# A change to a kernel

A Trainium2 kernel in raw Bass. Each change is traced through the code before it is run; then its result is given, and at the end why.

## The inputs

The reference program's inputs, by name, type and shape:

~~~text
L0_attn_hidden_states: float32 [16, 256, 256]
L0_attn_Wr: float32 [2048, 256]
L0_attn_Wk: float32 [2048, 256]
L0_attn_Wv: float32 [2048, 256]
L0_attn_Wo: float32 [256, 2048]
L0_attn_time_decay: float32 [16, 128]
L0_attn_time_first: float32 [16, 128]
L0_attn_time_mix_k: float32 [1, 1, 256]
L0_attn_time_mix_v: float32 [1, 1, 256]
L0_attn_time_mix_r: float32 [1, 1, 256]
L0_ffn_wq_gate: int32 [704, 256]
L0_ffn_s_gate: float32 [704]
L0_ffn_wq_up: int32 [704, 256]
L0_ffn_s_up: float32 [704]
L0_ffn_wq_down: int32 [256, 704]
L0_ffn_s_down: float32 [256]
L1_attn_w_qa: float32 [192, 256]
L1_attn_q_a_ln_w: float32 [192]
L1_attn_w_qb: float32 [3072, 192]
L1_attn_w_kva: float32 [128, 256]
L1_attn_kv_a_ln_w: float32 [64]
L1_attn_w_kvb: float32 [4096, 64]
L1_attn_w_o: float32 [256, 2048]
L1_ffn_router_w: float32 [32, 256]
L1_ffn_e_bias: float32 [32]
L1_ffn_W_gate: float32 [32, 256, 128]
L1_ffn_W_up: float32 [32, 256, 128]
L1_ffn_W_down: float32 [32, 128, 256]
L1_ffn_shared_gate: float32 [256, 256]
L1_ffn_shared_up: float32 [256, 256]
L1_ffn_shared_down: float32 [256, 256]
~~~

## The kernel

This version passes the check below. Parts that the changes do not touch are left out, as marked.

~~~python
import numpy as np
import concourse.bass as bass
from concourse import mybir
from contextlib import ExitStack
F32 = mybir.dt.float32
F32R = mybir.dt.float32r
BF16 = mybir.dt.bfloat16
U32 = mybir.dt.uint32
I32 = mybir.dt.int32
ALU = mybir.AluOpType
ACT = mybir.ActivationFunctionType
AX = mybir.AxisListType
P = 128
D = 256
KD = D // P
SEQ = 256
TOKENS = 16 * SEQ
BLK = 512
BS = BLK // SEQ
BT = BLK // P
NB = TOKENS // BLK
# ... lines 22 to 27 left out
        body(blk, first=False, last=False)
# ... lines 29 to 41 left out
def wait_first(eng, sem, value, passed):
    eng.wait_ge(sem, value)
    eng.sem_inc(passed, 1)
# ... lines 45 to 52 left out
    def sb(self, name, shape, dt=F32):
        return self.ctx.enter_context(self.nc.sbuf_tensor(f"{self.phase}_{name}", shape, dt))
    def ps(self, name):
        return self.ctx.enter_context(self.nc.psum_tensor(f"{self.phase}_{name}", [P, 512], F32))
    def sem(self, name):
        self.sems.append(self.nc.alloc_semaphore(name=f"{self.phase}_{name}"))
        return self.sems[-1]
def rows(dram, blk):
    return dram[bass.ds(blk * BLK, BLK), :].rearrange("(j p) d -> p j d", p=P)
# ... lines 62 to 89 left out
        consts_in = s.sem("consts_in")
        passed = s.sem("passed")
# ... lines 92 to 171 left out
            def rsqrt(blk):
                pool.wait_ge(var_done, blk + 1)
                nc.gpsimd.tensor_tensor(rstd[:, :], var_eps[:, :], minus_half[:, :], ALU.pow)\
                    .then_inc(rstd_done, 1)
# ... lines 176 to 392 left out
def ffn_phase(nc, ident_dram, wq_gate_up, wq_down, s_gate_up, s_down, x1, x2):
    with ExitStack() as ctx:
        s = Scope(nc, ctx, "ffn")
        ident = s.sb("ident", [P, P])
# ... lines 397 to 404 left out
        x_rows = s.sb("x_rows", [P, BT, D])
# ... lines 406 to 410 left out
        y_rows = s.sb("y_rows", [P, BT, D])
# ... lines 412 to 421 left out
        consts_in = s.sem("consts_in")
        passed = s.sem("passed")
        rows_in = s.sem("rows_in")
# ... lines 425 to 486 left out
        def _(act):
# ... lines 488 to 511 left out
            def body(blk, first, last, par):
                for j in range(HC):
# ... lines 514 to 516 left out
                    nc.scalar.activation(gate[:, j % 2, :], hid_ps[j % 2][0][:, :], ACT.Silu,
                                         scale=scale_hid[:, 0, j:j + 1]).then_inc(gate_done, 1)
# ... lines 519 to 525 left out
        def _(dve):
# ... lines 527 to 614 left out
        def _(pe):
# ... lines 616 to 680 left out
QLR = 192
QP = QLR // 2
KVL = 64
DN = 128
DR = 64
# ... lines 686 to 701 left out
def turns_before(seq, i, split_only=False):
    def counts(t, of):
# ... lines 704 to 711 left out
def attention_phase(nc, ident_dram, w_lat, w_heads, w_pe, ln_q, ln_kv, rope_q, rope_k, mask_dram, x2, x3):
    with ExitStack() as ctx:
# ... lines 714 to 716 left out
        ident = s.sb("ident", [P, P])
# ... lines 718 to 727 left out
        x_rows = s.sb("x_rows", [P, 2, D])
# ... lines 729 to 750 left out
        y_rows = s.sb("y_rows", [P, 2, D])
# ... lines 752 to 762 left out
        consts_in = s.sem("consts_in")
        passed = s.sem("passed")
        pe_in = s.sem("pe_in")
        raw_in = [s.sem("raw_in0"), s.sem("raw_in1")]
        rows_in = s.sem("rows_in")
# ... lines 768 to 808 left out
        CONSTS = 16 * 7
        def exists(seq):
            return not isinstance(seq, int) or 0 <= seq < NSEQ
        def late(seq):
            return not isinstance(seq, int) or seq > 0
# ... lines 814 to 840 left out
        def _(sp):
# ... lines 842 to 846 left out
            sp.dma_start(rq[:, :, :, :], rope_q).then_inc(consts_in, 16)
            sp.dma_start(rk[:, :, :, :], rope_k).then_inc(consts_in, 16)
# ... lines 849 to 851 left out
            sp.dma_start(x_rows[:, :, :], seq_rows(x2, 0)).then_inc(rows_in, 16)
# ... lines 853 to 858 left out
            sp.dma_start(x_rows[:, :, :], seq_rows(x2, 1)).then_inc(rows_in, 16)
            def store(seq):
                sp.wait_ge(normed, seq + 1)
                sp.dma_start(seq_rows(x3, seq), x_out[:, :, :]).then_inc(stored, 16)
            def slot(seq, par, v):
                if v == 0 and exists(seq + 2):
# ... lines 865 to 868 left out
                    sp.dma_start(x_rows[:, :, :], seq_rows(x2, seq + 2)).then_inc(rows_in, 16)
# ... lines 870 to 879 left out
        def _(pool):
            nc.gpsimd.memset(minus_half[:, :], -0.5).then_inc(half_set, 1)
            pool.wait_ge(half_set, 1)
            def latent_rstd(n):
                wait_first(pool, squared, n + 1, passed)
# ... lines 885 to 891 left out
            def rope_sum(n, tile, c):
                pool.wait_ge(q_turned, n + 1)
                nc.gpsimd.tensor_tensor(
                    q_rows[:, tile, 8 * c:8 * c + 8, KVL:KVL + DR],
                    q_cos[:, c, :].rearrange("p (h d) -> p h d", d=DR),
                    q_sin[:, c, :].rearrange("p (h d) -> p h d", d=DR), ALU.add).then_inc(q_pe_done, 1)
            def scale_probs(m, v):
                _, heads, keys = heads_of(v)
                pool.wait_ge(inv_done, m + 1)
                unit = probs[:, v % 3, :].rearrange("p (h k) -> p h k", k=keys)
                nc.gpsimd.tensor_tensor(
                    unit, unit,
                    row_inv[:, v % 3, 0:len(heads)].rearrange("p (h a) -> p h a", a=1)
                    .to_broadcast([P, len(heads), keys]), ALU.mult).then_inc(p_scaled, 1)
# ... lines 906 to 918 left out
            def slot(seq, par, v):
                of, _, v1 = unit_before(seq, v, 1)
# ... lines 921 to 940 left out
        def _(act):
            act.wait_ge(consts_in, CONSTS)
            nc.scalar.activation(wl_part[0][:, :, :], wl_raw[:, :, :], ACT.Copy).then_inc(wl_high, 1)
            act.wait_ge(pe_in, 16)
            for k in range(2):
                nc.scalar.activation(wq_part[0][0:QP, k, HEADS * KVL:],
                                     q_rows[0:QP, 1, 8 * k:8 * k + 8, :].rearrange("p h c -> p (h c)"),
                                     ACT.Copy).then_inc(wpe_high, 1)
# ... lines 949 to 955 left out
            def split_turn(kind, index, filled, seq, par):
                act.wait_ge(turn_filled, filled)
                if kind == "x":
                    out, src, scale = xt_part[0][:, :, :], turn_ps[:, :].rearrange("p (k t) -> p k t", k=KD), 1.0
                elif kind == "k":
                    out, src, scale = k_part[0][:, 1 - par, :], turn_ps[:, 0:SEQ], -1.0
                elif kind in ("q0", "q1"):
                    tile = int(kind[1])
                    out, src, scale = q_part[0][:, tile, index * 512:(index + 1) * 512], turn_ps[:, :], 1.0
# ... lines 965 to 969 left out
                else:
                    nc.scalar.activation(out, src, ACT.Copy, scale=scale).then_inc(turn_high, 1)
            def squares_of(n, ps=proj_ps):
# ... lines 973 to 978 left out
                nc.scalar.activation(squares[:, QLR:], ps[:, QLR:QLR + KVL], ACT.Square,
                                     scale=float(KVL) ** -0.5, accum_out=mean_sq[:, 1:2]).then_inc(squared, 1)
            def q_abs(n, tile, c, ps=proj_ps):
                act.wait_ge(q_ready, n + 1)
                nc.scalar.activation(q_rows[:, tile, 8 * c:8 * c + 8, 0:KVL],
                                     ps[:, :].rearrange("p (h c) -> p h c", c=KVL), ACT.Copy,
                                     scale=float(DN + DR) ** -0.5).then_inc(q_abs_done, 1)
# ... lines 986 to 1008 left out
            def probs_high(m, v):
                act.wait_ge(p_turned, m + 1)
                wait_reuse(act, summed, m, 2)
                nc.scalar.activation(p_part[0][:, v % 2, :], pt_ps[v % 2][:, :], ACT.Copy).then_inc(p_high, 1)
# ... lines 1013 to 1033 left out
            def slot(seq, par, v):
                of, _, v2 = unit_before(seq, v, 2)
                if exists(of):
                    probs_high(SLOTS * of + v2, v2)
                of, _, v4 = unit_before(seq, v, 4)
# ... lines 1039 to 1066 left out
        def _(dve):
            dve.wait_ge(consts_in, CONSTS)
# ... lines 1069 to 1087 left out
            def split_turn(kind, index, high, seq, par):
# ... lines 1089 to 1095 left out
                elif kind == "k":
                    nc.vector.scalar_tensor_tensor(k_part[1][:, 1 - par, :], turn_ps[:, 0:SEQ], -1.0,
                                                   k_part[0][:, 1 - par, :].bitcast(F32),
                                                   ALU.mult, ALU.subtract).then_inc(turn_read, 1)
# ... lines 1100 to 1108 left out
            def latent(n, t, ps=proj_ps):
# ... lines 1110 to 1114 left out
                at = QLR + KVL
# ... lines 1116 to 1125 left out
            def values_low(seq, par):
                dve.wait_ge(v_high, seq + 1)
                for b in range(2):
                    half = slice(b * KVL, (b + 1) * KVL)
# ... lines 1130 to 1132 left out
            def q_turn(n, ready, tile, c, ps=proj_ps):
# ... lines 1134 to 1139 left out
                for a in range(2):
                    half = slice(a * (DR // 2), (a + 1) * (DR // 2))
# ... lines 1142 to 1145 left out
            def mask_scores(seq, v):
# ... lines 1147 to 1149 left out
                wait_first(dve, scored, m + 1, passed)
# ... lines 1151 to 1172 left out
            def add_residual(seq, tile, filled):
# ... lines 1174 to 1180 left out
                nc.vector.bn_stats(stats[:, tile, :], y_rows[:, tile, :]).then_inc(turn_read, 1)
            def layer_norm(seq, read):
                wait_first(dve, turn_read, read, passed)
# ... lines 1184 to 1217 left out
            def slot(seq, par, v):
                mask_scores(seq, v)
                of, _, v1 = unit_before(seq, v, 1)
                if exists(of):
                    invert_sums(SLOTS * of + v1, v1)
                of, _, v2 = unit_before(seq, v, 2)
                if exists(of):
                    probs_low(SLOTS * of + v2, v2)
                of, _, v4 = unit_before(seq, v, 4)
# ... lines 1227 to 1265 left out
        def _(pe):
            pe.wait_ge(consts_in, CONSTS)
# ... lines 1268 to 1270 left out
            def transpose_x(turn, seq):
                pe.wait_ge(rows_in, 16 * (seq + 1))
# ... lines 1273 to 1346 left out
            def weighted_sums(seq, par, v):
# ... lines 1348 to 1352 left out
                j, at = (v, 0) if v < 4 else ((v - 4) // 2, v % 2 * SEQ)
# ... lines 1354 to 1365 left out
            def multiply(g):
# ... lines 1367 to 1369 left out
                for i in range(HG):
# ... lines 1371 to 1375 left out
                    at = (i % 2) * KVL
# ... lines 1377 to 1409 left out
            def slot(seq, par, v):
                of, _, v2 = unit_before(seq, v, 2)
# ... lines 1412 to 1444 left out
            def sums(seq, par, v):
# ... lines 1446 to 1448 left out
            def turn(seq, par, i, kind, index):
                at = turns_before(seq, i)
# ... lines 1451 to 1472 left out
E = 32
TOPK = 4
NG = 8
GE = E // NG
TOPG = 3
I = 128
SI = 256
SC = SI // P
CAP = -(-5 * TOKENS // (4 * E))
CH2 = CAP // 2
SLOTROWS = E * CAP
ROUTE_SCALE = 2.5
TILES = TOKENS // P
RING = 4
# ... lines 1487 to 1495 stand in the diff
            return [s.sb(name + "_high", shape, F32R), s.sb(name + "_low", shape, F32R)]
        ident = s.sb("ident", [P, P])
        counts = s.sb("counts", [P, E])
        bias = s.sb("bias", [P, BT, E])
# ... lines 1500 to 1512 stand in the diff
        choice = s.sb("choice", [P, BT, E])
        pair_max = s.sb("pair_max", [P, BT * NG, 2])
        pair_min = s.sb("pair_min", [P, BT * NG, 2])
        top1 = s.sb("top1", [P, BT * NG])
        low1 = s.sb("low1", [P, BT * NG])
        high2 = s.sb("high2", [P, BT * NG])
        top2 = s.sb("top2", [P, BT * NG])
# ... lines 1520 to 1560 stand in the diff
        var_eps = s.sb("var_eps", [P, 2, 2])
        rstd = s.sb("rstd", [P, 2, 2])
        xt_ps = [s.ps("xt0"), s.ps("xt1")]
        hid_ps = [[s.ps("gate0"), s.ps("up0")], [s.ps("gate1"), s.ps("up1")]]
        route_ps = s.ps("route")
        place_ps = s.ps("place")
        consts_in = s.sem("consts_in")
        passed = s.sem("passed")
        slots_zeroed = s.sem("slots_zeroed")
# ... lines 1570 to 1572 left out
        rows_in = [s.sem("rows_in0"), s.sem("rows_in1")]
# ... lines 1574 to 1579 left out
        chain = s.sem("router_chain")
        member_done = s.sem("member_done")
        places_done = s.sem("places_done")
        places_read = s.sem("places_read")
        slots_done = s.sem("slots_done")
        scattered = [s.sem("scattered0"), s.sem("scattered1")]
# ... lines 1586 to 1593 left out
        raw_in = [s.sem(f"raw_in{r}") for r in range(RING)]
# ... lines 1595 to 1598 left out
        slots_in = [s.sem(f"slots_in{r}") for r in range(RING)]
        e_turned = s.sem("e_turned")
# ... lines 1601 to 1603 left out
        e_up_ready = s.sem("e_up_ready")
        e_gate_done = s.sem("e_gate_done")
        e_hidden_done = s.sem("e_hidden_done")
        eh_high = s.sem("eh_high_done")
# ... lines 1608 to 1624 stand in the diff
        def over(eng, count, body):
            body(0)
            with eng.Fori(1, count - 1) as i:
                body(i)
            body(count - 1)
        def blocks(eng, body):
            def pair(i):
# ... lines 1632 to 1634 left out
        def rings(eng, count, body):
            def ring(i):
                for r in range(RING):
                    body(RING * i + r, i, r)
            over(eng, count // RING, ring)
        def ring_of(i, r, ahead):
            i = i + (r + ahead) // RING
            r = (r + ahead) % RING
            return RING * i + r, i, r
        def is_expert(e):
            return not isinstance(e, int) or 0 <= e < E
        def second(n):
            return not isinstance(n, int) or n >= 2
        def slot_rows(dram, e):
            return dram[bass.ds(e * CAP, CAP), :].rearrange("(a p) d -> p a d", p=CH2)
        block = ctx.enter_context(nc.Block())
        @block.sync
        def _(sp):
            sp.dma_start(xt_rows[:, :, :], rows(x3, 0)).then_inc(xt_in, 16)
            sp.dma_start(ident[:, :], ident_dram).then_inc(consts_in, 16)
            sp.dma_start(counts[:, :], counts_dram).then_inc(consts_in, 16)
# ... lines 1656 to 1662 stand in the diff
                if not (isinstance(e, int) and e < RING):
                    sp.wait_ge(in_low, e - RING + 1)
                    sp.wait_ge(down_low, e - RING + 1)
                sp.dma_start(w_raw[:, r, :], w_experts[bass.ds(e, 1), :, :].rearrange("a p c -> (a p) c"))\
                    .then_inc(raw_in[r], 16)
            def load(blk, i, par):
                if late(blk):
                    sp.wait_ge(transposed, blk)
                    sp.dma_start(xt_rows[:, :, :], rows(x3, blk)).then_inc(xt_in, 16)
# ... lines 1672 to 1690 stand in the diff
                sp.wait_ge(scattered[par], 16 * BT * TOPK * (NB // 2))
            for e in range(RING):
                load_slots(e, 0, e)
# ... lines 1694 to 1708 stand in the diff
        @block.gpsimd
# ... lines 1710 to 1716 stand in the diff
                for j in range(BT):
                    for k in range(TOPK):
                        nc.gpsimd.indirect_dma_start(
                            slots_dram,
                            bass.IndirectOffsetOnAxis(slot_now[:, par, j * TOPK + k:j * TOPK + k + 1], 0),
# ... lines 1722 to 1752 stand in the diff
            nc.scalar.activation(ws_part[0][:, :, :, :], ws_raw[:, :, :, :], ACT.Copy)
            nc.scalar.activation(wr_part[0][:, :, :], wr_raw[:, :, :], ACT.Copy).then_inc(ws_high, 1)
            def x_high(blk):
                act.wait_ge(transposed, blk + 1)
                if late(blk):
                    act.wait_ge(up_ready, SC * blk)
                for k in range(KD):
                    nc.scalar.activation(xt_part[0][:, k, :], hid_ps[k][0][:, :], ACT.Copy).then_inc(xt_high, 1)
            def scores(blk):
                act.wait_ge(logits_done, blk + 1)
                if late(blk):
                    act.wait_ge(places_read, blk)
# ... lines 1765 to 1768 left out
            def tokens(blk, i, par):
# ... lines 1770 to 1776 left out
                for c in range(SC):
# ... lines 1778 to 1780 left out
                    nc.scalar.activation(h_part[0][:, c, :], hidden[:, c, :], ACT.Copy).then_inc(h_high, 1)
# ... lines 1782 to 1784 left out
            def expert_in(e, i, r):
# ... lines 1786 to 1790 left out
                act.wait_ge(e_turned, e + 1)
                nc.scalar.activation(e_part[0][:, r % 2, :, :],
                                     xt_ps[r % 2][:, 0:KD * CAP].rearrange("p (k c) -> p k c", c=CAP),
                                     ACT.Copy).then_inc(e_high, 1)
            def expert_hidden(e, par, r):
# ... lines 1796 to 1800 left out
                if second(e):
                    act.wait_ge(y_ready, e - 1)
                nc.scalar.activation(w_part[0][:, par, EIN:], w_raw[:, r, EIN:], ACT.Copy).then_inc(down_high, 1)
                act.wait_ge(e_hidden_done, e + 1)
                nc.scalar.activation(eh_part[0][:, par, :], e_hidden[:, par, :], ACT.Copy).then_inc(eh_high, 1)
# ... lines 1806 to 1814 stand in the diff
                    expert_in(*ring_of(i, r, 1))
                expert_hidden(e, r % 2, r)
                if late(e):
                    expert_out(*ring_of(i, r, -1))
            rings(act, E, experts)
            expert_out(E - 1, E // RING - 1, RING - 1)
        @block.vector
        def _(dve):
            dve.wait_ge(consts_in, CONSTS)
# ... lines 1824 to 1832 left out
            def router(blk, i, par):
                base = ROUTER_LINKS * blk
                links = [0]
                def link(instruction):
                    links[0] += 1
                    instruction.then_inc(chain, 1)
                    wait_first(dve, chain, base + links[0], passed)
# ... lines 1840 to 1849 left out
                link(v.tensor_tensor(group_sum[:, :, :].rearrange("p t g -> p (t g)"), top1[:, :], top2[:, :],
                                     ALU.add))
                for j in range(BT):
                    last = v.max(best[:, j, :], group_sum[:, j, :])
                link(last)
# ... lines 1855 to 1869 stand in the diff
                                     .to_broadcast([P, BT * NG, GE]), ALU.mult))
                link(v.tensor_scalar(choice[:, :, :], choice[:, :, :], 0.0, None, ALU.add))
                for j in range(BT):
                    last = v.max(best[:, j, :], choice[:, j, :])
                link(last)
# ... lines 1875 to 1936 stand in the diff
                dve.wait_ge(rows_in[par], 16 * (i + 1))
                for h in range(2):
# ... lines 1939 to 1945 stand in the diff
                nc.vector.tensor_tensor(xt_part[1][:, k, :], hid_ps[k][0][:, :],
                                        xt_part[0][:, k, :].bitcast(F32), ALU.subtract).then_inc(xt_low, 1)
            def shared_hidden(blk):
# ... lines 1949 to 1961 left out
            def tokens(blk, i, par):
# ... lines 1963 to 1973 left out
            def expert_hidden(e, par, r):
# ... lines 1975 to 1978 left out
                nc.vector.tensor_tensor(e_hidden[:, par, :], hid_ps[par][1][:, 0:CAP], e_gate[:, par, :],
                                        ALU.mult).then_inc(e_hidden_done, 1)
# ... lines 1981 to 1987 left out
            def experts(e, i, r):
                if is_expert(e + 1):
                    expert_in(*ring_of(i, r, 1))
# ... lines 1991 to 2007 stand in the diff
                if second(n):
                    dve.wait_ge(normed, n - 1)
                wait_first(dve, added, 2 * n + 2, passed)
# ... lines 2011 to 2018 left out
            def apply_norm(n, i, r):
# ... lines 2020 to 2022 left out
                for t in range(2):
                    row = total[:, bass.ds(2 * n + t, 1), :].rearrange("p a d -> p (a d)")
# ... lines 2025 to 2030 left out
        def _(pe):
            pe.wait_ge(consts_in, CONSTS)
# ... lines 2033 to 2056 left out
            def tokens(blk, _, par):
# ... lines 2058 to 2072 left out
                pe.wait_ge(member_done, blk + 1)
                pe.wait_ge(score_done, blk + 1)
                if late(blk):
                    pe.wait_ge(places_read, blk)
# ... lines 2077 to 2091 left out
                            last = nc.tensor.matmul(xt_ps[j // 2][:, (j % 2) * D:(j % 2 + 1) * D],
                                                    h_part[hp][:, c, j * P:(j + 1) * P], ws_part[wp][:, 2, c, :],
                                                    start=(c == 0 and i == 0), stop=(c == SC - 1 and i == 2))
                last.then_inc(shared_done, 1)
# ... lines 2096 to 2102 stand in the diff
                    for a in range(2):
                        at = k * CAP + a * CH2
                        last = nc.tensor.transpose(xt_ps[r % 2][:, at:at + CH2],
                                                   e_rows[:, r, a, k * P:(k + 1) * P], ident[0:CH2, 0:CH2])
                last.then_inc(e_turned, 1)
# ... lines 2108 to 2120 left out
            def expert_out(e, i, r):
                pe.wait_ge(eh_low, e + 1)
                pe.wait_ge(down_low, e + 1)
                if late(e):
                    pe.wait_ge(y_copied, e)
# ... lines 2126 to 2132 left out
            def experts(e, i, r):
# ... lines 2134 to 2136 left out
                if late(e):
                    expert_out(*ring_of(i, r, -1))
            rings(pe, E, experts)
            expert_out(E - 1, E // RING - 1, RING - 1)
def rwkv_attention_moe_program(nc, a, out):
# ... lines 2142 to 2155 stand in the diff
    cos = np.cos(np.concatenate([angle, angle], 1))
    sin = np.sin(np.concatenate([-angle, angle], 1))
    rope = np.stack([cos, sin]).reshape(2, 2, P, DR).transpose(2, 0, 1, 3).astype(np.float32)
    later = np.triu(np.ones((P, P), np.float32), 1)
    return {
        "ident": np.eye(P, dtype=np.float32),
        "rope_k": rope,
        "rope_q": rope * np.float32((DN + DR) ** -0.5),
# ... lines 2164 to 2170 stand in the diff
    def by_chunk(w):
        return w.reshape(CH, P, KD, P).transpose(0, 3, 2, 1).reshape(CH, P, D)
    def by_part(w):
        return w.reshape(KD, P, -1).transpose(1, 0, 2)
    qb = t["L1_attn_w_qb"].reshape(HEADS, DN + DR, QLR)
# ... lines 2176 to 2218 left out
~~~

## The check

Each version is built for the chip and then run in the instruction-level simulator with its race detector on. The run must end, and the outputs must be finite and agree with the reference within bounds. A version can fail by a data race, a semaphore race, a deadlock, NaN or inf, wrong values, a read of memory that it has not written, or a refusal by the build. The simulator fills memory that was never written with NaN and refuses most reads of bytes that still belong to an earlier tile.

## Change 1, to the kernel above

~~~diff
--- before.py
+++ after.py
@@ -1487,9 +1487,13 @@
 EIN = 2 * KD * I
 EW = EIN + D
 PAST_END = 65536.0
-ROUTER_LINKS = 29
-def moe_phase(nc, ident_dram, router_w, e_bias, counts_dram, earlier_dram, w_experts, w_shared, zero_rows,
-              x3, slots_dram, y_dram, out):
+ROUTER_LINKS = 23
+ROW = D + E + 1
+IDCOL = D + E
+SUMS = 2
+SUMROWS = TOKENS + P
+def moe_phase(nc, ident_dram, router_w, e_bias, counts_dram, earlier_dram, tokens_dram, w_experts, w_shared,
+              empty_rows, x3, slots_dram, sums_dram, out):
     with ExitStack() as ctx:
         s = Scope(nc, ctx, "moe")
         def both(name, shape):
@@ -1500,13 +1504,14 @@
         earlier = s.sb("earlier", [P, P], BF16)
         ones = s.sb("ones", [P, P], BF16)
         earlier_f = s.sb("earlier_f", [P, P])
-        zeros = s.sb("zeros", [P, D])
+        empty = s.sb("empty", [P, ROW])
+        token_f = s.sb("token_f", [P, BT])
         ws_raw = s.sb("ws_raw", [P, 3, KD, SI])
         ws_part = both("ws", [P, 3, KD, SI])
         wr_raw = s.sb("wr_raw", [P, KD, E])
         wr_part = both("wr", [P, KD, E])
         x_out = s.sb("x_out", [P, 2, 2, D])
-        x_rows = s.sb("x_rows", [P, 2, BT, D])
+        x_rows = s.sb("x_rows", [P, 2, BT, ROW])
         xt_rows = s.sb("xt_rows", [P, BT, D])
         xt_part = both("xt", [P, KD, BLK])
         score = s.sb("score", [P, BT, E])
@@ -1520,41 +1525,37 @@
         group_sum = s.sb("group_sum", [P, BT, NG])
         best = s.sb("best", [P, BT, 8])
         best_at = s.sb("best_at", [P, BT, 8], U32)
-        group_at = s.sb("group_at", [P, BT, 8])
-        expert_at = s.sb("expert_at", [P, BT, 8])
-        in_group = s.sb("in_group", [P, TOPG, BT, NG])
+        in_group = s.sb("in_group", [P, BT, TOPG, NG])
         group_mask = s.sb("group_mask", [P, BT, NG])
-        chosen = s.sb("chosen", [P, TOPK, BT, E])
-        picked = s.sb("picked", [P, TOPK, BT, E])
-        pair_sum = s.sb("pair_sum", [P, 2, BT, E])
+        chosen = s.sb("chosen", [P, BT, TOPK, E])
+        pair_sum = s.sb("pair_sum", [P, BT, 2, E])
         member = s.sb("member", [P, BT, E], BF16)
         pair_member = s.sb("pair_member", [P, 2, E])
         block_member = s.sb("block_member", [P, E])
         members = s.sb("members", [P, E], BF16)
         members_f = s.sb("members_f", [P, E])
-        weight_k = s.sb("weight_k", [P, BT, TOPK])
-        place_k = s.sb("place_k", [P, BT, TOPK])
+        member_score = s.sb("member_score", [P, BT, E])
         weight_sum = s.sb("weight_sum", [P, BT])
         weight_inv = s.sb("weight_inv", [P, BT])
+        place_e = s.sb("place_e", [P, BT, TOPK, E])
+        place_k = s.sb("place_k", [P, BT, TOPK])
         full = s.sb("full", [P, BT, TOPK])
         slot_f = s.sb("slot_f", [P, BT, TOPK])
         slot_now = s.sb("slot_now", [P, 2, BT * TOPK], U32)
-        slot_at = s.sb("slot_at", [P, TILES, TOPK], U32)
-        gather_now = s.sb("gather_now", [P, RING, 2 * TOPK], U32)
-        weight = s.sb("weight", [P, TILES * TOPK])
         gate = s.sb("gate", [P, 2, BLK])
         hidden = s.sb("hidden", [P, 2, BLK])
         h_part = both("h", [P, 2, BLK])
         total = s.sb("total", [P, TILES, D])
         w_raw = s.sb("w_raw", [P, RING, EW])
         w_part = both("w", [P, 2, EW])
-        e_rows = s.sb("e_rows", [CH2, RING, 2, D])
+        e_rows = s.sb("e_rows", [CH2, RING, 2, ROW])
+        e_weight = s.sb("e_weight", [CH2, RING, 2, 1])
         e_part = both("e", [P, 2, KD, CAP])
         e_gate = s.sb("e_gate", [P, 2, CAP])
         e_hidden = s.sb("e_hidden", [P, 2, CAP])
         eh_part = both("eh", [P, 2, CAP])
         y_rows = s.sb("y_rows", [CH2, RING, 2, D])
-        y_in = s.sb("y_in", [P, RING, 2, TOPK, D])
+        y_in = s.sb("y_in", [P, RING, SUMS, 2, D])
         stats = s.sb("stats", [P, 2, 2, 6])
         moments = s.sb("moments", [P, 2, 2, 2])
         minus_half = s.sb("minus_half", [P, 2])
@@ -1608,17 +1609,16 @@
         eh_low = s.sem("eh_low_done")
         y_ready = s.sem("y_ready")
         y_copied = s.sem("y_copied")
-        y_stored = [s.sem(f"y_stored{r}") for r in range(RING)]
-        y_cleared = s.sem("y_cleared")
-        gather_set = s.sem("gather_set")
-        gathered = [s.sem(f"gathered{r}") for r in range(RING)]
+        y_added = [s.sem(f"y_added{r}") for r in range(RING)]
+        sums_in = [s.sem(f"sums_in{r}") for r in range(RING)]
         added = s.sem("added")
+        sums_zeroed = s.sem("sums_zeroed")
         stats_done = s.sem("stats_done")
         var_done = s.sem("var_done")
         rstd_done = s.sem("rstd_done")
         normed = s.sem("normed")
         stored = [s.sem("stored0"), s.sem("stored1")]
-        CONSTS = 16 * (4 + BT + 2)
+        CONSTS = 16 * (5 + BT + 2)
         PAIRS = TILES // 2
         def late(n):
             return not isinstance(n, int) or n > 0
@@ -1656,7 +1656,8 @@
             sp.dma_start(earlier_f[:, :], earlier_dram).then_inc(consts_in, 16)
             sp.dma_start(ws_raw[:, :, :, :].rearrange("p a k c -> p (a k c)"), w_shared).then_inc(consts_in, 16)
             sp.dma_start(wr_raw[:, :, :], router_w.rearrange("(k p) e -> p k e", p=P)).then_inc(consts_in, 16)
-            sp.dma_start(zeros[:, :], zero_rows).then_inc(consts_in, 16)
+            sp.dma_start(empty[:, :], empty_rows).then_inc(consts_in, 16)
+            sp.dma_start(token_f[:, :], tokens_dram).then_inc(consts_in, 16)
             for j in range(BT):
                 sp.dma_start(bias[:, j, :], e_bias.partition_broadcast(P)).then_inc(consts_in, 16)
             def load_w(e, i, r):
@@ -1672,19 +1673,28 @@
                 if second(blk):
                     wait_first(sp, total_done, blk - 1, passed)
                     wait_first(sp, scattered[par], 16 * BT * TOPK * i, passed)
-                sp.dma_start(x_rows[:, par, :, :], rows(x3, blk)).then_inc(rows_in[par], 16)
+                sp.dma_start(x_rows[:, par, :, 0:D], rows(x3, blk)).then_inc(rows_in[par], 16)
                 if isinstance(blk, int) and blk == 0:
                     sp.wait_ge(consts_in, CONSTS)
-                    for a in range(SLOTROWS // P):
-                        sp.dma_start(slots_dram[a * P:(a + 1) * P, :], zeros[:, :]).then_inc(slots_zeroed, 16)
+                    half = SLOTROWS // CH2 // 2
+                    for a in range(2):
+                        sp.dma_start(slots_dram[a * half * CH2:(a + 1) * half * CH2, :]
+                                     .rearrange("(b p) d -> p b d", p=CH2),
+                                     empty[0:CH2, :].rearrange("p (a d) -> p a d", a=1)
+                                     .to_broadcast([CH2, half, ROW])).then_inc(slots_zeroed, 16)
+                    for a in range(SUMS):
+                        sp.dma_start(sums_dram[a].rearrange("(b p) d -> p b d", p=P),
+                                     empty[:, 0:D].rearrange("p (a d) -> p a d", a=1)
+                                     .to_broadcast([P, SUMROWS // P, D])).then_inc(sums_zeroed, 16)
             blocks(sp, load)
             def load_slots(e, i, r):
                 if not (isinstance(e, int) and e < RING):
-                    sp.wait_ge(e_turned, e - RING + 1)
+                    wait_first(sp, e_turned, e - RING + 1, passed)
+                    wait_first(sp, y_added[r], 32 * i, passed)
                 sp.dma_start(e_rows[:, r, :, :], slot_rows(slots_dram, e)).then_inc(slots_in[r], 16)
-            def store_y(e, i, r):
-                sp.wait_ge(y_copied, e + 1)
-                sp.dma_start(slot_rows(y_dram, e), y_rows[:, r, :, :]).then_inc(y_stored[r], 16)
+                sp.dma_start(e_weight[:, r, :, :], slot_rows(slots_dram, e)[:, :, bass.ds(e + D, 1)],
+                             allow_slow_non_contiguous=True)\
+                    .then_inc(slots_in[r], 16)
             for e in range(RING):
                 load_w(e, 0, e)
             for par in range(2):
@@ -1694,15 +1704,26 @@
             def experts(e, i, r):
                 if is_expert(e + RING):
                     load_w(e + RING, i + 1, r)
-                    load_slots(e + RING, i + 1, r)
-                if late(e):
-                    store_y(*ring_of(i, r, -1))
+                if is_expert(e - 1 + RING) and late(e):
+                    before, i1, r1 = ring_of(i, r, -1)
+                    load_slots(before + RING, i1 + 1, r1)
             rings(sp, E, experts)
-            store_y(E - 1, E // RING - 1, RING - 1)
+            def load_sums(n, i, r):
+                if not (isinstance(n, int) and n < RING):
+                    sp.wait_ge(added, 2 * (n - RING) + 2)
+                for a in range(SUMS):
+                    sp.dma_start(y_in[:, r, a, :, :], sums_dram[a][bass.ds(n * 2 * P, 2 * P), :]
+                                 .rearrange("(t p) d -> p t d", p=P)).then_inc(sums_in[r], 16)
+            for r in range(RING):
+                sp.wait_ge(y_added[r], 32 * (E // RING))
+            for n in range(RING):
+                load_sums(n, 0, n)
             def store(n, i, r):
                 sp.wait_ge(normed, n + 1)
                 sp.dma_start(out[bass.ds(n * 2 * P, 2 * P), :].rearrange("(t p) d -> p t d", p=P),
                              x_out[:, r % 2, :, :]).then_inc(stored[r % 2], 16)
+                if not isinstance(n, int) or n + RING < PAIRS:
+                    load_sums(n + RING, i + 1, r)
             rings(sp, PAIRS, store)
             sp.wait_ge(stored[0], 16 * (PAIRS // 2))
             sp.wait_ge(stored[1], 16 * (PAIRS // 2))
@@ -1710,7 +1731,7 @@
         def _(pool):
             nc.gpsimd.memset(minus_half[:, :], -0.5).then_inc(consts_set, 1)
             pool.wait_ge(consts_set, 1)
-            pool.wait_ge(slots_zeroed, 16 * (SLOTROWS // P))
+            pool.wait_ge(slots_zeroed, 32)
             def scatter(blk, i, par):
                 pool.wait_ge(slots_done, blk + 1)
                 wait_first(pool, rows_in[par], 16 * (i + 1), passed)
@@ -1722,31 +1743,25 @@
                             x_rows[:, par, j, :], None, bounds_check=SLOTROWS - 1, oob_is_err=False)\
                             .then_inc(scattered[par], 16)
             blocks(pool, scatter)
-            nc.gpsimd.memset(y_in[:, :, :, :, :], 0.0).then_inc(y_cleared, 1)
-            for r in range(RING):
-                pool.wait_ge(y_stored[r], 16 * (E // RING))
-            pool.wait_ge(y_cleared, 1)
-            def gather(n, i, r):
-                if not (isinstance(n, int) and n < RING):
-                    pool.wait_ge(added, 2 * (n - RING) + 2)
-                nc.gpsimd.tensor_copy(gather_now[:, r, :], slot_at[:, bass.ds(2 * n, 2), :]
-                                      .rearrange("p a k -> p (a k)")).then_inc(gather_set, 1)
-                wait_first(pool, gather_set, n + 1, passed)
-                for k in range(TOPK):
-                    for t in range(2):
-                        at = t * TOPK + k
-                        nc.gpsimd.indirect_dma_start(
-                            y_in[:, r, t, k, :], None, y_dram,
-                            bass.IndirectOffsetOnAxis(gather_now[:, r, at:at + 1], 0),
-                            bounds_check=SLOTROWS - 1, oob_is_err=False).then_inc(gathered[r], 16)
-                if late(n):
-                    rsqrt(n - 1, (r - 1) % 2)
+            pool.wait_ge(sums_zeroed, 16 * SUMS)
+            def add_rows(e, i, r):
+                pool.wait_ge(y_copied, e + 1)
+                if not (isinstance(e, int) and e < SUMS):
+                    _, before, r2 = ring_of(i, r, -SUMS)
+                    wait_first(pool, y_added[r2], 32 * before + 32, passed)
+                for a in range(2):
+                    nc.gpsimd.indirect_dma_start(
+                        sums_dram[r % SUMS], bass.IndirectOffsetOnAxis(e_rows[:, r, a, IDCOL:ROW].bitcast(U32), 0),
+                        y_rows[:, r, a, :], None, bounds_check=SUMROWS - 1, oob_is_err=True,
+                        compute_op=ALU.add).then_inc(y_added[r], 16)
+            rings(pool, E, add_rows)
             def rsqrt(n, par):
                 pool.wait_ge(var_done, n + 1)
                 nc.gpsimd.tensor_tensor(rstd[:, par, :], var_eps[:, par, :], minus_half[:, :], ALU.pow)\
                     .then_inc(rstd_done, 1)
-            rings(pool, PAIRS, gather)
-            rsqrt(PAIRS - 1, (PAIRS - 1) % 2)
+            def rsqrt_pair(n, i, r):
+                rsqrt(n, r % 2)
+            rings(pool, PAIRS, rsqrt_pair)
         @block.scalar
         def _(act):
             act.wait_ge(consts_in, CONSTS)
@@ -1806,9 +1821,11 @@
             def expert_out(e, i, r):
                 act.wait_ge(y_ready, e + 1)
                 if not (isinstance(e, int) and e < RING):
-                    act.wait_ge(y_stored[r], 16 * i)
-                nc.scalar.activation(y_rows[:, r, :, :], route_ps[0:CH2, :].rearrange("p (a d) -> p a d", a=2),
-                                     ACT.Copy).then_inc(y_copied, 1)
+                    act.wait_ge(y_added[r], 32 * i)
+                for a in range(2):
+                    last = nc.scalar.activation(y_rows[:, r, a, :], route_ps[0:CH2, a * D:(a + 1) * D], ACT.Copy,
+                                                scale=e_weight[:, r, a, :])
+                last.then_inc(y_copied, 1)
             expert_in(0, 0, 0)
             def experts(e, i, r):
                 if is_expert(e + 1):
@@ -1855,15 +1872,13 @@
                 for j in range(BT):
                     last = v.max_index(best_at[:, j, :], best[:, j, :], group_sum[:, j, :])
                 link(last)
-                link(v.tensor_copy(group_at[:, :, :], best_at[:, :, :]))
-                for g in range(TOPG):
-                    last = v.tensor_tensor(in_group[:, g, :, :],
-                                           counts[:, 0:NG].rearrange("p (a g) -> p a g", a=1)
-                                           .to_broadcast([P, BT, NG]),
-                                           group_at[:, :, g:g + 1].to_broadcast([P, BT, NG]), ALU.is_equal)
-                link(last)
-                link(v.tensor_tensor(group_mask[:, :, :], in_group[:, 0, :, :], in_group[:, 1, :, :], ALU.add))
-                link(v.tensor_tensor(group_mask[:, :, :], group_mask[:, :, :], in_group[:, 2, :, :], ALU.add))
+                link(v.tensor_tensor(in_group[:, :, :, :],
+                                     counts[:, 0:NG].rearrange("p (a b g) -> p a b g", a=1, b=1)
+                                     .to_broadcast([P, BT, TOPG, NG]),
+                                     best_at[:, :, 0:TOPG].rearrange("p t (k a) -> p t k a", a=1)
+                                     .to_broadcast([P, BT, TOPG, NG]), ALU.is_equal))
+                link(v.tensor_reduce(group_mask[:, :, :], in_group[:, :, :, :].rearrange("p t k g -> p t g k"),
+                                     axis=AX.X, op=ALU.add))
                 link(v.tensor_tensor(choice[:, :, :].rearrange("p t (g e) -> p (t g) e", e=GE),
                                      choice[:, :, :].rearrange("p t (g e) -> p (t g) e", e=GE),
                                      group_mask[:, :, :].rearrange("p t (g a) -> p (t g) a", a=1)
@@ -1875,62 +1890,50 @@
                 for j in range(BT):
                     last = v.max_index(best_at[:, j, :], best[:, j, :], choice[:, j, :])
                 link(last)
+                link(v.tensor_tensor(chosen[:, :, :, :],
+                                     counts[:, :].rearrange("p (a b e) -> p a b e", a=1, b=1)
+                                     .to_broadcast([P, BT, TOPK, E]),
+                                     best_at[:, :, 0:TOPK].rearrange("p t (k a) -> p t k a", a=1)
+                                     .to_broadcast([P, BT, TOPK, E]), ALU.is_equal))
+                link(v.tensor_tensor(pair_sum[:, :, :, :], chosen[:, :, 0:2, :], chosen[:, :, 2:4, :], ALU.add))
+                link(v.tensor_tensor(member[:, :, :], pair_sum[:, :, 0, :], pair_sum[:, :, 1, :], ALU.add))
+                dve.sem_inc(member_done, 1)
                 if late(blk):
                     add_shared(blk - 1, i + par - 1, 1 - par)
-                link(v.tensor_copy(expert_at[:, :, :], best_at[:, :, :]))
                 shared_hidden(blk)
-                for k in range(TOPK):
-                    last = v.tensor_tensor(chosen[:, k, :, :],
-                                           counts[:, :].rearrange("p (a e) -> p a e", a=1)
-                                           .to_broadcast([P, BT, E]),
-                                           expert_at[:, :, k:k + 1].to_broadcast([P, BT, E]), ALU.is_equal)
-                link(last)
-                link(v.tensor_tensor(pair_sum[:, :, :, :], chosen[:, 0:2, :, :], chosen[:, 2:4, :, :], ALU.add))
-                v.tensor_tensor(member[:, :, :], pair_sum[:, 0, :, :], pair_sum[:, 1, :, :], ALU.add)\
-                    .then_inc(member_done, 1)
-                for k in range(TOPK):
-                    last = v.tensor_tensor(picked[:, k, :, :], chosen[:, k, :, :], score[:, :, :], ALU.mult)
-                link(last)
-                link(v.tensor_reduce(weight_k[:, :, :].rearrange("p t k -> p k t"), picked[:, :, :, :],
-                                     axis=AX.X, op=ALU.add))
                 more = not (isinstance(blk, int) and blk == NB - 1)
+                link(v.tensor_tensor(member_score[:, :, :], member[:, :, :], score[:, :, :], ALU.mult))
                 if more:
                     x_low(blk + 1, 0)
-                link(v.tensor_reduce(weight_sum[:, :], weight_k[:, :, :], axis=AX.X, op=ALU.add))
+                link(v.tensor_reduce(weight_sum[:, :], member_score[:, :, :], axis=AX.X, op=ALU.add))
                 if more:
                     x_low(blk + 1, 1)
                 link(v.tensor_scalar(weight_sum[:, :], weight_sum[:, :], 1e-20, None, ALU.add))
                 shared_low(blk, 0)
                 link(v.reciprocal(weight_inv[:, :], weight_sum[:, :]))
                 shared_low(blk, 1)
-                link(v.tensor_tensor(weight_k[:, :, :], weight_k[:, :, :],
-                                     weight_inv[:, :].rearrange("p (t a) -> p t a", a=1)
-                                     .to_broadcast([P, BT, TOPK]), ALU.mult))
+                if second(blk):
+                    dve.wait_ge(scattered[par], 16 * BT * TOPK * i)
+                v.scalar_tensor_tensor(x_rows[:, par, :, D:IDCOL], member_score[:, :, :], ROUTE_SCALE,
+                                       weight_inv[:, :].rearrange("p (t a) -> p t a", a=1)
+                                       .to_broadcast([P, BT, E]), ALU.mult, ALU.mult)
+                v.tensor_copy(x_rows[:, par, :, IDCOL:ROW].rearrange("p t a -> p (t a)").bitcast(U32), token_f[:, :])
                 dve.wait_ge(places_done, blk + 1)
-                places = place_ps[:, 0:BT * E].rearrange("p (t e) -> p t e", e=E)
-                for k in range(TOPK):
-                    last = v.tensor_tensor(picked[:, k, :, :], chosen[:, k, :, :], places, ALU.mult)
-                last.then_inc(places_read, 1)
+                places = place_ps[:, 0:BT * E].rearrange("p (t a e) -> p t a e", a=1, e=E)\
+                    .to_broadcast([P, BT, TOPK, E])
+                v.tensor_tensor(place_e[:, :, :, :], chosen[:, :, :, :], places, ALU.mult).then_inc(places_read, 1)
                 dve.wait_ge(places_read, blk + 1)
                 v.tensor_tensor(pair_member[:, :, :], member[:, 0:2, :], member[:, 2:4, :], ALU.add)
-                link(v.tensor_reduce(place_k[:, :, :].rearrange("p t k -> p k t"), picked[:, :, :, :],
-                                     axis=AX.X, op=ALU.add))
+                link(v.tensor_reduce(place_k[:, :, :], place_e[:, :, :, :], axis=AX.X, op=ALU.add))
                 v.tensor_tensor(block_member[:, :], pair_member[:, 0, :], pair_member[:, 1, :], ALU.add)
                 link(v.tensor_scalar(full[:, :, :], place_k[:, :, :], float(CAP), None, ALU.is_ge))
                 v.tensor_tensor(members_f[:, :], members_f[:, :], block_member[:, :], ALU.add)
-                link(v.scalar_tensor_tensor(slot_f[:, :, :], expert_at[:, :, 0:TOPK], float(CAP),
+                link(v.scalar_tensor_tensor(slot_f[:, :, :], best_at[:, :, 0:TOPK], float(CAP),
                                             place_k[:, :, :], ALU.mult, ALU.add))
                 v.tensor_copy(members[:, :], members_f[:, :])
-                link(v.scalar_tensor_tensor(slot_f[:, :, :], full[:, :, :], PAST_END, slot_f[:, :, :],
-                                            ALU.mult, ALU.add))
-                link(v.tensor_scalar(full[:, :, :], full[:, :, :], -ROUTE_SCALE, ROUTE_SCALE, ALU.mult, ALU.add))
-                v.tensor_tensor(weight[:, bass.ds(blk * BT * TOPK, BT * TOPK)],
-                                weight_k[:, :, :].rearrange("p t k -> p (t k)"),
-                                full[:, :, :].rearrange("p t k -> p (t k)"), ALU.mult)
-                if second(blk):
-                    dve.wait_ge(scattered[par], 16 * BT * TOPK * i)
-                v.tensor_copy(slot_now[:, par, :], slot_f[:, :, :].rearrange("p t k -> p (t k)"))
-                v.tensor_copy(slot_at[:, bass.ds(blk * BT, BT), :], slot_f[:, :, :]).then_inc(slots_done, 1)
+                v.tensor_scalar(token_f[:, :], token_f[:, :], float(BLK), None, ALU.add)
+                v.scalar_tensor_tensor(slot_now[:, par, :].rearrange("p (t k) -> p t k", k=TOPK), full[:, :, :],
+                                       PAST_END, slot_f[:, :, :], ALU.mult, ALU.add).then_inc(slots_done, 1)
                 assert links[0] == ROUTER_LINKS, links[0]
             def add_shared(blk, i, par):
                 dve.wait_ge(shared_done, blk + 1)
@@ -1939,7 +1942,7 @@
                     last = nc.vector.tensor_tensor(
                         total[:, bass.ds(blk * BT + 2 * h, 2), :],
                         xt_ps[h][:, :].rearrange("p (t d) -> p t d", d=D),
-                        x_rows[:, par, 2 * h:2 * h + 2, :], ALU.add)
+                        x_rows[:, par, 2 * h:2 * h + 2, 0:D], ALU.add)
                 last.then_inc(total_done, 1)
             def x_low(blk, k):
                 dve.wait_ge(xt_high, KD * blk + k + 1)
@@ -1991,17 +1994,13 @@
                 expert_hidden(e, r % 2, r)
             rings(dve, E, experts)
             def combine(n, i, r):
-                dve.wait_ge(gathered[r], 16 * 2 * TOPK * (i + 1))
-                for k in range(TOPK):
-                    for t in range(2):
-                        if k > 0:
-                            dve.wait_ge(chain, NB * ROUTER_LINKS + 8 * n + 2 * (k - 1) + t + 1)
-                        row = total[:, bass.ds(2 * n + t, 1), :].rearrange("p a d -> p (a d)")
-                        last = nc.vector.scalar_tensor_tensor(
-                            row, y_in[:, r, t, k, :], weight[:, bass.ds((2 * n + t) * TOPK + k, 1)], row,
-                            ALU.mult, ALU.add)
-                        last.then_inc(chain, 1)
-                wait_first(dve, chain, NB * ROUTER_LINKS + 8 * n + 8, passed)
+                dve.wait_ge(sums_in[r], 16 * SUMS * (i + 1))
+                for a in range(SUMS):
+                    if a > 0:
+                        dve.wait_ge(chain, NB * ROUTER_LINKS + SUMS * n + a)
+                    pair = total[:, bass.ds(2 * n, 2), :]
+                    nc.vector.tensor_tensor(pair, y_in[:, r, a, :, :], pair, ALU.add).then_inc(chain, 1)
+                wait_first(dve, chain, NB * ROUTER_LINKS + SUMS * n + SUMS, passed)
                 for t in range(2):
                     row = total[:, bass.ds(2 * n + t, 1), :].rearrange("p a d -> p (a d)")
                     nc.vector.bn_stats(stats[:, r % 2, t, :], row).then_inc(added, 1)
@@ -2096,7 +2095,7 @@
             blocks(pe, tokens)
             pe.wait_ge(total_done, NB)
             def expert_turn(e, i, r):
-                pe.wait_ge(slots_in[r], 16 * (i + 1))
+                pe.wait_ge(slots_in[r], 32 * (i + 1))
                 if second(e):
                     pe.wait_ge(e_low, e - 1)
                 for k in range(KD):
@@ -2142,14 +2141,14 @@
     x1 = nc.dram_tensor("x1", (TOKENS, D), F32).ap()
     x2 = nc.dram_tensor("x2", (TOKENS, D), F32).ap()
     x3 = nc.dram_tensor("x3", (TOKENS, D), F32).ap()
-    slots = nc.dram_tensor("slots", (SLOTROWS, D), F32).ap()
-    slots_out = nc.dram_tensor("slots_out", (SLOTROWS, D), F32).ap()
+    slots = nc.dram_tensor("slots", (SLOTROWS, ROW), F32).ap()
+    sums = [nc.dram_tensor(f"sums{a}", (SUMROWS, D), F32).ap() for a in range(SUMS)]
     rwkv_phase(nc, a["x_t"], a["x"], a["rkvo"], a["decay"], a["first"], a["mixes"], x1)
     ffn_phase(nc, a["ident"], a["ffn_gate_up"], a["ffn_down"], a["ffn_s_gate_up"], a["ffn_s_down"], x1, x2)
     attention_phase(nc, a["ident"], a["mla_latent"], a["mla_heads"], a["mla_pe"], a["mla_ln_q"], a["mla_ln_kv"],
                     a["rope_q"], a["rope_k"], a["mask"], x2, x3)
-    moe_phase(nc, a["ident"], a["router_w"], a["e_bias"], a["counts"], a["earlier"], a["experts"], a["shared"],
-              a["zeros"], x3, slots, slots_out, out)
+    moe_phase(nc, a["ident"], a["router_w"], a["e_bias"], a["counts"], a["earlier"], a["tokens"], a["experts"],
+              a["shared"], a["empty"], x3, slots, sums, out)
 def constants():
     inv = np.float32(1.0) / np.float32(10000.0) ** (np.arange(0, DR, 2, dtype=np.float32) / np.float32(DR))
     angle = np.outer(np.arange(SEQ, dtype=np.float32), inv.astype(np.float32)).astype(np.float32)
@@ -2164,7 +2163,9 @@
         "mask": np.concatenate([np.zeros((P, P), np.float32), later * np.float32(MASKED)], 1),
         "counts": np.tile(np.arange(E, dtype=np.float32), (P, 1)),
         "earlier": later,
-        "zeros": np.zeros((P, D), np.float32),
+        "tokens": np.arange(BLK, dtype=np.float32).reshape(BT, P).T,
+        "empty": np.concatenate([np.zeros((P, IDCOL), np.uint32),
+                                 (TOKENS + np.arange(P, dtype=np.uint32)).reshape(P, 1)], 1).view(np.float32),
     }
 def layouts(t):
     x = t["L0_attn_hidden_states"].reshape(TOKENS, D)
~~~

### Trace

**Step 1. Hunks in order.**
- Constants: `ROUTER_LINKS` 29→23, `ROW`=289, `IDCOL`=288, `SUMS`=2, `SUMROWS`=4224.
- SBUF: `empty`, `token_f`, `e_weight`, `member_score` and `place_e` are new; `x_rows` and `e_rows` widen to ROW; `y_in` is halved; `weight`, `slot_at`, `gather_now` and `picked` go.
- Semaphores: `y_added[4]`, `sums_in[4]` and `sums_zeroed` replace `y_stored`, `gathered`, `gather_set` and `y_cleared`; CONSTS grows by 16.
- SP: two slot fills, two sums fills, an `e_weight` load, a `load_slots` one expert later, `load_sums`.
- Pool: `add_rows` (accumulating scatter) replaces the gather; rsqrt gets its own ring.
- ACT: `expert_out` scales by `e_weight`.
- DVE: router rewritten; `combine` adds two sums.
- PE: `slots_in` wait becomes 32 per turn. Host and DRAM arrays follow.

**Step 2. Constants count.** Transfers on `consts_in`: ident, counts, earlier_f, ws_raw, wr_raw, empty, token_f, and BT=4 biases. That is 11, and `16 * (5 + BT + 2)` = 176 = 16·11. It agrees.

**Step 3. Links.** Removed: the `group_at` copy, one mask add, the `expert_at` copy, the `picked` score product, the `weight_k` reduce, the `weight_k` normalise, the `slot_f` PAST_END link and the `full` rescale: minus 8. Added: `member` and `member_score`: plus 2. 29−6 = 23, so the assertion holds, and `combine` starts from NB·23 = 184.

**Step 4. Router dependencies on DVE.** The Trainium skill warns that a same-engine read after write needs a semaphore.
- `in_group`, `group_mask`, `chosen`, `pair_sum`, `member`, `member_score`, `weight_sum` and `weight_inv` are each linked before their reader.
- `place_e` is closed by `dve.wait_ge(places_read, blk + 1)`.
- `pair_member` is read after the `place_k` link, which sits behind it in the FIFO.
- `full` and `slot_f` are linked before `slot_now`.
- `token_f` is rewritten near the block's end and read in the next block after many links.

Does `dve.sem_inc(member_done, 1)` fire too early, being a sequencer instruction? The preceding link has already waited on the chain for the `member` instruction itself, so its completion is established.

**Step 5. Reuse of `member`, `score`, `place_ps`.** `member` of block b+1 is written after block b's `places_done` wait, so PE has read it. ACT writes `score` only after `act.wait_ge(places_read, blk)`; `member_score` is read before that increment. PE's place matmul still waits for `places_read`. The earlier `member_done` only releases PE sooner, and `shared_hidden` now comes after it.

**Step 6. Operand legality.** `best_at` (U32) is compared with F32 counts; VectorE converts integers to fp32, exact for small indices. The widest patterns have three free dimensions, such as [4,4,32] with zero steps. `place_e` reads one PSUM input and one SBUF input. The id column write is `"p t a -> p (t a)"` on steps 289 and 1 with a=1; merging with a size-one dimension leaves one step of 289. How the builder merges it is not printed. The float value is cast to an integer by the copy: token = 512·blk+128·j+p, and `tokens` is j·128+p.

**Step 7. `x_rows` tail.** DVE writes columns 256..288 of half `par` after `scattered[par]` ≥ 256·i, for blk ≥ 2. Block 0: no wait. Block 2, i=1: 256, exactly block 0's sixteen scatters. Block 7, i=3: 768. SP refills only `0:D`, disjoint. Pool scatters after `slots_done`, behind both tail writes in DVE order.

**Step 8. Slot filling.** CAP=160, CH2=80, SLOTROWS=5120; half = 32, and each transfer covers 2560 rows, row b·80+p receiving `empty[p]`. Pool waits for 32 = 2·16. Every byte of the 289 columns is defined. The sums fills cover 33·128 = 4224 rows with zeros, and Pool waits for 32.

**Step 9. Loads of slots.** `load_slots` increments `slots_in[r]` by 16+16, matching PE's 32·(i+1). The weight column is D+e, the one DVE filled for expert e.
- SP e=0: none. e=1: loads 4, waits `e_turned` ≥ 1 and `y_added[0]` ≥ 32.
- e=4: loads 7 in ring slot 3, waits `y_added[3]` ≥ 32.
- e=28: loads 31, waits `y_added[3]` ≥ 224. e=29..31: nothing.

All 28 later experts are loaded once.

Can this block? At SP's e, slots through e+2 are loaded and SP needs expert e−1 added. ACT reaches `expert_out(e-1)` after `expert_in(e+1)` and `expert_hidden(e)`, whose inputs are loaded. PE's turn distance is in left-out lines; `xt_ps` has only two buffers, so a turn beyond e+2 is not suggested. No cycle appears.

**Step 10. ACT and `y_rows`.** `act.wait_ge(y_added[r], 32 * i)` frees `y_rows[r]`. The scale is [80,1], a legal pointer operand. `e_weight` arrives before PE's wait and thus before `y_ready`, and is overwritten only after `y_added`, which follows `y_copied`.

**Step 11. Accumulating scatters.** The Trainium skill says that accumulates to the same bytes need a wait and that indices in one transfer must be unique.
- Expert e waits for expert e−2, the previous user of that sum. e=2: `y_added[0]` ≥ 32; e=5 (i=1, r=1): ring slot 3, before=0, 32; e=31: slot 1, before=7, 256.
- Neighbour e−1 uses the other sum.
- Within one half, real tokens are distinct and unused slots carry 4096+p, distinct by p.

What of a=0 against a=1 of one expert, which nothing orders? Real tokens have one slot per expert. An unused slot p in both halves names the same row 4096+p. That requires an expert holding fewer than 80 tokens. There are 16384 choices over 32 experts, mean 512 against capacity 160, so both halves are normally full. Router data and bias are not printed; a starved expert would expose an unordered pair on a padding row. The values there are zero, so only the race detector could object.

**Step 12. Is the index stable during the transfer?** `e_rows` is reloaded only after `wait_first(sp, y_added[r], 32 * i, passed)`. Its last column is outside the columns transposed.

**Step 13. Combine.** SP waits for 256 on all four `y_added`. `load_sums` posts 32 per n; DVE waits 32·(i+1). Chain values: n=0 gives 185, 186; n=15 gives 215, 216. `y_in` reuse: n=4 waits `added` ≥ 2, after the adds of n=0; n=15 waits 24. The last loads come from n=11. Pool's rsqrt follows `var_done`, which lies behind `normed` ≥ n−1, so `rstd` is free.

**Step 14. Space.** `y_in` alone falls by 16 KiB against roughly 2 KiB of widening, so no sum is needed.

**Step 15. Weighing.** No certain fault is found. The riskiest new access is the pair of unordered accumulating scatters: real rows are kept apart by one slot per token and expert, and consecutive users of a sum by `wait_first(pool, y_added[r2], 32 * before + 32, passed)`. The padding-row overlap depends on a starved expert. Second is the builder's acceptance of the strided id column. The forecast is a pass, with a data race as the main alternative.

Verdict before the run: it passes the check (chance of passing: 72 in 100).

### Result

The version failed with a data race.

~~~text
RaceCondition: Single-core race (core 0)
READ(sums0) without proper synchronization with prior op WRITE(sums0) that updates moe_y_added2 to 16, but this READ only waited on moe_y_added2 >= 0. Both are SDMA packets (numbered per (queue, engine) ring, over the whole run, in the order their producers registered them): prior is packet #132 on SWDGE queue 0 (qPoolDynamic) engine 0; current is packet #133 on SWDGE queue 0 (qPoolDynamic) engine 0: same ring (engine 0), but no packet from #132 up to (not including) #133 carries DMB, and a bit on the later packet itself orders nothing before it. Remedy: DMB on the earlier packet (or one betwe [cut]
Prior Instruction I-12721 :  PL DMACopy out=[dt.float32@sums0_set:[[256, 4224], [1, 256]]] in=[dt.float32@moe_y_rows_set+1024:[[2048, 80], [1, 256]], dt.uint32@moe_e_rows_set+1444:[[2312, 80], [1, 1]], R[Pool_val_4223_12719]] queue=qPoolDynamic mode=Copy oob_is_err=True cce_op=AluOpType.add single_packet=False ant_dge_precooked=False  update:S[moe_y_added2]+=16
Current Instruction I-12724 :  PL DMACopy out=[dt.float32@sums0_set:[[256, 4224], [1, 256]]] in=[dt.float32@moe_y_rows_set+1280:[[2048, 80], [1, 256]], dt.uint32@moe_e_rows_set+1733:[[2312, 80], [1, 1]], R[Pool_val_4223_12722]] queue=qPoolDynamic mode=Copy oob_is_err=True cce_op=AluOpType.add single_packet=False ant_dge_precooked=False  update:S[moe_y_added2]+=16
~~~

## Trying a fix

Step 11 found the hazard but dismissed it. The cut message names `sums0` and `moe_y_added2`: I-12721 and I-12724 are halves a=0 and a=1 for slot 2. The second waits only for 0. It must wait for 16; distinct padding rows would need a wider layout.

~~~diff
--- before.py
+++ after.py
@@ -1751,4 +1751,6 @@
                     wait_first(pool, y_added[r2], 32 * before + 32, passed)
                 for a in range(2):
+                    if a > 0:
+                        wait_first(pool, y_added[r], 32 * i + 16, passed)
                     nc.gpsimd.indirect_dma_start(
                         sums_dram[r % SUMS], bass.IndirectOffsetOnAxis(e_rows[:, r, a, IDCOL:ROW].bitcast(U32), 0),
~~~

The second half is issued only after the first half's full 16 increments, so its read of a padding row follows the write. Totals stay at 32 per expert, so the other waits on `y_added` keep their values. Pool waits for a transfer it has already issued, which cannot deadlock. No space is added. The remaining risk is a second fault in `load_sums`, `combine` or the values, which the stopped run did not reach. Chance of passing: 83 in 100.

The patched version passed the check.

The run confirms that the wait between the halves removes the reported race, and that loads, sums and values pass; the patched version was not run on a chip. The patch cures the fault and keeps the accumulating sums, but gives up the overlap of one expert's two scatters.

## Why change 1 failed

The deciding rule is in the Trainium skill's page on DMA: an accumulate reads its destination and writes it later, and nothing holds the bytes in between. Even within one ring, a read after an earlier write is not ordered without a wait. Before the change each expert stored its own rows of `y_dram`, with plain writes.

On a chip the printed data suggest no harm. Real tokens differ between halves of an expert. The only rows both can name are 4096+p; there zeros are added, and `load_sums` reads rows 0 to 4095 only. Whether the checker saw such a row or used a coarser footprint, the message does not show.

The trace in hindsight. Step 11 reached the exact pair, "a=0 against a=1 of one expert, which nothing orders", and saw that "only the race detector could object". It then discounted it because the mean load is 512 against a capacity of 160. That mean bounds no single expert: nothing printed shows every expert receiving at least 160 tokens, and any expert below 80 puts padding ids in both halves. The report names expert 2, while experts 0 and 1 had issued the same unordered pair before it; that fits a check that compares rows and a starved expert 2, but no row is printed.

Step 15 ranked this as the riskiest access but rested on a wait for an earlier user of the sum, which does not stand between the halves, and on the uniqueness of real tokens, which leaves the padding rows open. The recounts in steps 2, 3 and 13 hold.

To carry over. When plain stores become accumulating scatters split over several DMAs, require a semaphore wait or an explicit Pool drain between every two that target one tensor, including those of one loop body, unless their indices are disjoint for padding too. An average load does not prove that disjointness.
